# Scratch placement for the setup phase of a two-layer fused GNN kernel with hand-written semaphores

A Trainium2 kernel in raw Bass, reviewed for correctness before it was run.

## The reference

~~~python
import numpy as np
import jax
import jax.numpy as jnp
def _softmax(x, axis=-1):
    return jax.nn.softmax(x, axis=axis)
def _gelu(x):
    return jax.nn.gelu(x, approximate=True)
def _silu(x):
    return jax.nn.silu(x)
def _sigmoid(x):
    return jax.nn.sigmoid(x)
def _layernorm(x, axis=-1, eps=1e-05):
    m = jnp.mean(x, axis=axis, keepdims=True)
    v = jnp.var(x, axis=axis, keepdims=True)
    return (x - m) / jnp.sqrt(v + eps)
def _scatter_add(tgt, idx, src, axis=0):
    return tgt.at[idx].add(src)
def _segment_sum(src, seg, n):
    return jax.ops.segment_sum(src, seg, n)
kernel_name = 'mk_gnn_resnorm_d2_gnn_r8_7e9587'
def setup_inputs(seed: int=0):
    np.random.seed(seed)
    _w = jnp.asarray
    def _rec_inputs():
        import jax
        import jax.numpy as jnp
        _gk = jax.random.key(seed)
        x = -0.0001006 + 1 * jax.random.normal(jax.random.fold_in(_gk, 1), (12500, 96), jnp.float32)
        _s = jax.random.randint(jax.random.fold_in(_gk, 2), (100000,), 0, 12500, jnp.int32)
        _d = jax.random.randint(jax.random.fold_in(_gk, 3), (100000,), 0, 12500, jnp.int32)
        _loop = jnp.arange(12500, dtype=jnp.int32)
        src = jnp.concatenate([_s, _d, _loop])
        dst = jnp.concatenate([_d, _s, _loop])
        _o = jnp.argsort(dst, stable=True)
        src = src[_o]
        dst = dst[_o]
        edge_attr_96 = 5.93493e-05 + 1.00006 * jax.random.normal(jax.random.fold_in(_gk, 12), (212500, 96), jnp.float32)
        return (x, src, dst, edge_attr_96)
    x, src, dst, edge_attr_96 = _rec_inputs()
    def _L0_gnn_setup():
        import jax, jax.numpy as jnp
        import numpy as np
        EPS = 1e-07
        BETA = 1.0
        key = jax.random.key(seed)
        k1, k2, k3, k4 = jax.random.split(key, 4)
        N, E, D_IN, D_OUT = (6250, 100000, 96, 96)
        feat = jax.random.normal(k1, (N, D_IN), dtype=jnp.float32)
        src = jax.random.randint(k2, (E,), 0, N, dtype=jnp.int32)
        dst = jax.random.randint(k3, (E,), 0, N, dtype=jnp.int32)
        W = jax.random.normal(k4, (D_IN, D_OUT), dtype=jnp.float32) / np.sqrt(D_IN)
        b = jnp.zeros((D_OUT,), dtype=jnp.float32)
        return {'feat': feat, 'src': src, 'dst': dst, 'W': W, 'b': b}
    _L0_gnn_all = _L0_gnn_setup()
    _L0_gnn_in = {k: v for k, v in _L0_gnn_all.items() if k in ('W', 'b')}
    del _L0_gnn_all
    def _L1_gnn_setup():
        import jax, jax.numpy as jnp
        import numpy as np
        N_NODES = 6250
        N_EDGES = 100000
        IN_DIM = 96
        NUM_HEADS = 8
        HEAD_DIM = IN_DIM // NUM_HEADS
        key = jax.random.key(seed)
        ks = jax.random.split(key, 11)
        s = 1.0 / np.sqrt(IN_DIM)
        return {'x': jax.random.normal(ks[0], (N_NODES, IN_DIM), dtype=jnp.float32), 'edge_index': jax.random.randint(ks[1], (2, N_EDGES), 0, N_NODES, dtype=jnp.int64), 'edge_attr': jax.random.normal(ks[2], (N_EDGES, IN_DIM), dtype=jnp.float32), 'Wq': jax.random.normal(ks[3], (IN_DIM, IN_DIM), dtype=jnp.float32) * s, 'bq': jax.random.normal(ks[4], (IN_DIM,), dtype=jnp.float32) * s, 'Wk': jax.random.normal(ks[5], (IN_DIM, IN_DIM), dtype=jnp.float32) * s, 'bk': jax.random.normal(ks[6], (IN_DIM,), dtype=jnp.float32) * s, 'We': jax.random.normal(ks[7], (IN_DIM, IN_DIM), dtype=jnp.float32) * s, 'be': jax.random.normal(ks[8], (IN_DIM,), dtype=jnp.float32) * s, 'Wv': jax.random.normal(ks[9], (IN_DIM, IN_DIM), dtype=jnp.float32) * s, 'bv': jax.random.normal(ks[10], (IN_DIM,), dtype=jnp.float32) * s}
    _L1_gnn_all = _L1_gnn_setup()
    _L1_gnn_in = {k: v for k, v in _L1_gnn_all.items() if k in ('Wq', 'bq', 'Wk', 'bk', 'We', 'be', 'Wv', 'bv')}
    del _L1_gnn_all
    return {'x': x, 'src': src, 'dst': dst, 'edge_attr_96': edge_attr_96, 'L0_gnn_W': _L0_gnn_in['W'], 'L0_gnn_b': _L0_gnn_in['b'], 'L1_gnn_Wq': _L1_gnn_in['Wq'], 'L1_gnn_bq': _L1_gnn_in['bq'], 'L1_gnn_Wk': _L1_gnn_in['Wk'], 'L1_gnn_bk': _L1_gnn_in['bk'], 'L1_gnn_We': _L1_gnn_in['We'], 'L1_gnn_be': _L1_gnn_in['be'], 'L1_gnn_Wv': _L1_gnn_in['Wv'], 'L1_gnn_bv': _L1_gnn_in['bv']}
def reference(x, src, dst, edge_attr_96, L0_gnn_W, L0_gnn_b, L1_gnn_Wq, L1_gnn_bq, L1_gnn_Wk, L1_gnn_bk, L1_gnn_We, L1_gnn_be, L1_gnn_Wv, L1_gnn_bv):
    import jax
    import jax.numpy as jnp
    def _L0_gnn_ref(feat, src, dst, W, b):
        import jax, jax.numpy as jnp
        import numpy as np
        EPS = 1e-07
        BETA = 1.0
        N = feat.shape[0]
        m = jax.nn.relu(feat[src]) + EPS
        logits = BETA * m
        seg_max = jax.ops.segment_max(logits, dst, num_segments=N)
        ex = jnp.exp(logits - seg_max[dst])
        denom = jax.ops.segment_sum(ex, dst, num_segments=N)
        a = ex / denom[dst]
        msg = jax.ops.segment_sum(a * m, dst, num_segments=N)
        feats = feat + msg
        return feats @ W + b
    def _L1_gnn_ref(x, edge_index, edge_attr, Wq, bq, Wk, bk, We, be, Wv, bv):
        import jax, jax.numpy as jnp
        import numpy as np
        N_NODES = 6250
        N_EDGES = 100000
        IN_DIM = 96
        NUM_HEADS = 8
        HEAD_DIM = IN_DIM // NUM_HEADS
        N = x.shape[0]
        H, D = (NUM_HEADS, HEAD_DIM)
        Q_h = (x @ Wq + bq).reshape(N, H, D)
        K_h = (x @ Wk + bk).reshape(N, H, D)
        V_h = (x @ Wv + bv).reshape(N, H, D)
        E = (edge_attr @ We + be).reshape(-1, H, D)
        src_idx = edge_index[0]
        dst_idx = edge_index[1]
        src = K_h[src_idx]
        dest = Q_h[dst_idx]
        score = src * dest / jnp.sqrt(jnp.asarray(D, x.dtype))
        score = score * E
        score = jnp.exp(jnp.clip(score.sum(-1, keepdims=True), -5.0, 5.0))
        msg = V_h[src_idx] * score
        wV = jax.ops.segment_sum(msg, dst_idx, num_segments=N)
        Z = jax.ops.segment_sum(score, dst_idx, num_segments=N)
        h_out = wV / (Z + 1e-06)
        return h_out.reshape(N, H * D)
    edge_index = jnp.stack([src, dst])
    x = _layernorm(x + _L0_gnn_ref(x, src, dst, L0_gnn_W, L0_gnn_b), axis=-1)
    x = _layernorm(x + _L1_gnn_ref(x, edge_index, edge_attr_96, L1_gnn_Wq, L1_gnn_bq, L1_gnn_Wk, L1_gnn_bk, L1_gnn_We, L1_gnn_be, L1_gnn_Wv, L1_gnn_bv), axis=-1)
    return x
_drawn_inputs = setup_inputs
def setup_inputs(seed=0):
    import zlib
    import numpy as np
    out = dict(_drawn_inputs(seed))
    spreads = {'L0_gnn_b': (0.0, 0.1)}
    factors = {}
    for name, (base, spread) in spreads.items():
        noise = np.random.default_rng([zlib.crc32(name.encode()), seed]).standard_normal(out[name].shape)
        drawn = base * np.exp(spread * noise) if base else spread * noise
        out[name] = jnp.asarray(drawn.astype(out[name].dtype))
    for name, factor in factors.items():
        out[name] = (out[name] * factor).astype(out[name].dtype)
    return out
~~~

## The kernel before

This version failed with a data race:

~~~text
RaceCondition: Single-core race (core 0)
WRITE(sums) without proper synchronization with prior op READ(sums) which is DVE instruction #2, but this WRITE is only synchronized with DVE instructions through #0.
Prior Instruction I-1642 : DVE TensorCopy wait:S[s_dve]>=1 out=[dt.float32@onehot_set:[[2048, 128], [1, 1661]]] in=[dt.int32@sums_set+14480:[[18816, 128], [1, 1661]]]  update:S[s_dve]++1
Current Instruction I-452 :  PL TensorScalarPtr wait:S[s_xin5]>=16 out=[dt.float32@sums_set+13536:[[18816, 128], [192, 14], [1, 96]]] in=[dt.float32@xs_set+6720:[[9408, 128], [1, 1344]], 0, 0.0000001] op0=AluOpType.max reverse0=False op1=AluOpType.add reverse1=False apply_transpose=False is_tensor_scalar_addr=False is_scalar_tensor_tensor=False is_tensor_tensor_scan=False negate_second_output=False  update:S[s_m]++1
~~~

~~~python
from contextlib import ExitStack
import concourse.bass as bass
from concourse import mybir
from concourse.alu_op_type import AluOpType as ALU
FP32 = mybir.dt.float32
I32 = mybir.dt.int32
U16 = mybir.dt.uint16
BF16 = mybir.dt.bfloat16
ACT = mybir.ActivationFunctionType
AX = mybir.AxisListType
DVE_ENGINE = mybir.EngineType.DVE
PE_ENGINE = mybir.EngineType.PE
SP_ENGINE = mybir.EngineType.SP
P = 128
NODES, EDGES, D, HEADS = 12500, 212500, 96, 8
HD = D // HEADS
NT = -(-NODES // P)
ET = -(-EDGES // P)
LAST_ROWS = NODES - (NT - 1) * P
G = 4
RING = 4
BODY = G * RING
TURNS = -(-(ET + NT - 1) // BODY)
SCOLS = -(-((TURNS + 1) * BODY) // P)
STEPS = SCOLS * P
W0 = 2 * D
W1 = D + HEADS
C = 7
CHUNKS = NT // C
BLOCKS = 7
BT = NT // BLOCKS
TINY = 1e-37
EPS_MSG, EPS_LN, EPS_Z, CLIP = 1e-7, 1e-5, 1e-6, 5.0
def build(nc, x, ids, dst_last, edge_t, w0, wqkv, we, out):
    ctx = ExitStack()
    with ctx:
        def sb(name, shape, dt=FP32):
            return ctx.enter_context(nc.sbuf_tensor(name, shape, dt))
        def ps(name, shape, dt=FP32):
            return ctx.enter_context(nc.psum_tensor(name, shape, dt))
        def sem(name):
            return ctx.enter_context(nc.semaphore(name))
        table0 = nc.dram_tensor("table0", (NT * P, W0), FP32, kind="Internal").ap()
        table1 = nc.dram_tensor("table1", (NT * P, 2 * D), FP32, kind="Internal").ap()
        steps_dram = nc.dram_tensor("steps_dram", (4, STEPS), I32, kind="Internal").ap()
        xs = sb("xs", [P, NT, D])
        sums = sb("sums", [P, NT * W0])
        qs = sb("qs", [P, NT * D])
        rows = sb("rows", [P, RING, G, W0])
        onehot = sb("onehot", [P, RING, G, P])
        score = sb("score", [P, G, HEADS])
        idx = sb("idx", [P, RING, G], I32)
        src_t = sb("src_t", [P, STEPS], U16)
        rel_t = sb("rel_t", [P, STEPS], BF16)
        step_tab = sb("step_tab", [4, STEPS], I32)
        iota_n = sb("iota_n", [P, P])
        ident = sb("ident", [P, P])
        w0_sb = sb("w0_sb", [D + 1, D])
        wqkv_sb = sb("wqkv_sb", [D + 1, 3 * D])
        we_sb = sb("we_sb", [D + 1, D])
        xt = sb("xt", [D + 1, 2, C * P])
        ys = sb("ys", [P, 2, C, D])
        bn = sb("bn", [P, C, 6])
        mv = sb("mv", [P, C, 2])
        std = sb("std", [P, C])
        scale = sb("scale", [P, 2, C, 2])
        zr = sb("zr", [P, 2, C, HEADS])
        xmax = sb("xmax", [P, BLOCKS])
        gmax = sb("gmax", [P, 3])
        used = [0]
        def carve(home, shape, dt=FP32, parts=P):
            n = 1
            for c in shape:
                n *= c
            t = home[0:parts, used[0]:used[0] + n]
            used[0] += n
            if dt != FP32:
                t = t.bitcast(dt)
            if len(shape) == 2:
                t = t.rearrange("p (a b) -> p a b", b=shape[1])
            if len(shape) == 3:
                t = t.rearrange("p (a b c) -> p a b c", b=shape[1], c=shape[2])
            return t
        ids_g = carve(qs, [SCOLS, 2 * P], I32)
        rel_s = carve(qs, [SCOLS, P])
        src_s = carve(qs, [SCOLS, P])
        hit = carve(qs, [ET])
        small = carve(qs, [5, SCOLS])
        pack = carve(qs, [4, SCOLS])
        pack_i = carve(qs, [P], I32, 4 * SCOLS)
        step_i = carve(qs, [SCOLS], I32)
        iota_p = carve(qs, [P], I32)
        iota_s = carve(qs, [SCOLS], I32)
        assert used[0] <= NT * D
        last_i = rows[:, :, :, :].rearrange("p a b c -> p (a b c)")[:, 0:ET].bitcast(I32)
        end_step = onehot[:, :, :, :].rearrange("p a b c -> p (a b c)")[:, 0:ET]
        used[0] = NT * W1
        ea = carve(sums, [RING, G, P], parts=D + 1)
        onehot_t = carve(sums, [2, G, P])
        vals = carve(sums, [2, G, W1])
        prod = carve(sums, [G, D])
        iota_e = carve(sums, [ET], I32)
        assert used[0] <= NT * W0
        sums0 = sums[:, :].rearrange("p (k c) -> p k c", c=W0)
        sums1 = sums[:, 0:NT * W1].rearrange("p (k c) -> p k c", c=W1)
        kv_ring = rows[:, :, :, :].rearrange("p a b c -> p (a b c)")[:, 0:2 * C * 2 * D].rearrange(
            "p (a k c) -> p a k c", a=2, c=2 * D)
        feat = onehot[:, :, :, :].rearrange("p a b c -> p (a b c)")[:, 0:2 * C * D].rearrange(
            "p (a k c) -> p a k c", a=2, c=D)
        banks = ps("banks", [P, 8, 512])
        flat = banks[:, :, :].rearrange("p a b -> p (a b)")
        ps_sum0 = [banks[:, 2 * b:2 * b + 2, :].rearrange("p a (c d) -> p a c d", d=256) for b in range(2)]
        ps_tr = flat[0:D, 0:C * P]
        ps_qn = banks[:, 0:2, :]
        ps_h = banks[:, 2:4, :]
        ps_kv = banks[:, 4:8, :]
        ps_e = [banks[:, b, 0:G * D] for b in range(2)]
        ps_q = [banks[:, 2 + b, 0:G * D] for b in range(2)]
        ps_t = banks[:, 4, :].rearrange("p (a b) -> p a b", b=P)
        ps_sum1 = [banks[:, 5 + b, 0:G * W1].rearrange("p (a b) -> p a b", b=W1) for b in range(2)]
        ps_misc = banks[:, 7, :]
        s_last = sem("s_last")
        s_x = [sem(f"s_xin{b}") for b in range(BLOCKS)]
        s_w = sem("s_w")
        s_iota = sem("s_iota")
        s_dve = sem("s_dve")
        s_step = sem("s_step")
        s_ids = sem("s_ids")
        s_tin = sem("s_tin")
        s_tps = sem("s_tps")
        s_tcp = sem("s_tcp")
        s_pack = sem("s_pack")
        s_tab = sem("s_tab")
        s_gm = sem("s_gm")
        s_gall = sem("s_gall")
        s_gneg = sem("s_gneg")
        s_m = sem("s_m")
        s_exp0 = sem("s_exp0")
        s_t0 = sem("s_t0")
        s_t0w = [sem(f"s_t0w{b}") for b in range(BLOCKS)]
        s_slot = sem("s_slot")
        s_rows = [sem(f"s_rows{r}") for r in range(RING)]
        s_hot = sem("s_hot")
        s_sum = sem("s_sum")
        s_add = sem("s_add")
        s_fch = sem("s_fch")
        s_feat = sem("s_feat")
        s_ftr = sem("s_ftr")
        s_ft = sem("s_ft")
        s_h = sem("s_h")
        s_y = sem("s_y")
        s_bn = sem("s_bn")
        s_ag = sem("s_ag")
        s_var = sem("s_var")
        s_std = sem("s_std")
        s_rec = sem("s_rec")
        s_scale = sem("s_scale")
        s_x1 = sem("s_x1")
        s_xcp = sem("s_xcp")
        s_ytr = sem("s_ytr")
        s_yt = sem("s_yt")
        s_qkv = sem("s_qkv")
        s_qcp = sem("s_qcp")
        s_kvcp = sem("s_kvcp")
        s_kvw = [sem(f"s_kvw{r}") for r in range(2)]
        s_zero = sem("s_zero")
        s_ones = sem("s_ones")
        s_slot1 = sem("s_slot1")
        s_rows1 = [sem(f"s_rows1_{r}") for r in range(RING)]
        s_ea = [sem(f"s_ea{r}") for r in range(RING)]
        s_hot1 = sem("s_hot1")
        s_tr = sem("s_tr")
        s_trc = sem("s_trc")
        s_eu = sem("s_eu")
        s_qe = sem("s_qe")
        s_mid = sem("s_mid")
        s_clip = sem("s_clip")
        s_exp1 = sem("s_exp1")
        s_vals = sem("s_vals")
        s_sum1 = sem("s_sum1")
        s_add1 = sem("s_add1")
        s_zch = sem("s_zch")
        s_out1 = sem("s_out1")
        s_y1 = sem("s_y1")
        s_bn1 = sem("s_bn1")
        s_ag1 = sem("s_ag1")
        s_var1 = sem("s_var1")
        s_std1 = sem("s_std1")
        s_rec1 = sem("s_rec1")
        s_scale1 = sem("s_scale1")
        s_y2 = sem("s_y2")
        s_out = [sem(f"s_stored{b}") for b in range(2)]
        nodes = "(k p) c -> p k c"
        why = "the step table is clamped to the tiles when it is made"
        def step_values(engine, row, at, top):
            return nc.values_load_multi_w_load_instructions(
                step_tab[row:row + 1, bass.ds(at, G)], engines=[engine], min_val=0, max_val=top,
                skip_runtime_bounds_check_because=why)[1]
        def chunk_loop(engine, part):
            part(0, 0, 0, True, 0)
            part(1, 1, 0, True, 1)
            with engine.Fori(0, (CHUNKS - 2) // 2) as i:
                for b in range(2):
                    part(i * 2 + (2 + b), b, i + 1, True, 2)
            part(CHUNKS, 0, CHUNKS // 2, False, 2)
            part(CHUNKS + 1, 1, CHUNKS // 2, False, 3)
        block = ctx.enter_context(nc.Block())
        @block.sync
        def _(sp):
            sp.dma_start(last_i, dst_last.to_broadcast([P, ET])).then_inc(s_last, 16)
            for b in range(BLOCKS):
                sp.dma_start(xs[:, b * BT:(b + 1) * BT, :],
                             x[b * BT * P:(b + 1) * BT * P].rearrange(nodes, p=P)).then_inc(s_x[b], 16)
            sp.dma_start(w0_sb[:, :], w0).then_inc(s_w, 16)
            sp.dma_start(wqkv_sb[:, :], wqkv).then_inc(s_w, 16)
            sp.dma_start(we_sb[:, :], we).then_inc(s_w, 16)
            for b in range(BLOCKS):
                sp.wait_ge(s_t0, b + 1)
                sp.dma_start(table0[b * BT * P:(b + 1) * BT * P].rearrange(nodes, p=P),
                             sums0[:, b * BT:(b + 1) * BT]).then_inc(s_t0w[b], 16)
            sp.wait_ge(s_pack, 1)
            sp.dma_start(steps_dram.rearrange("q (j s) -> (q j) s", s=P), pack_i).then_inc(s_tab, 16)
            sp.wait_ge(s_tab, 16)
            sp.dma_start(step_tab[:, :], steps_dram).then_inc(s_tab, 16)
            with sp.Fori(0, CHUNKS // 2) as i:
                for b in range(2):
                    sp.wait_ge(s_kvcp, i * 2 + (b + 1))
                    sp.dma_start(table1[bass.ds(i * (2 * C * P) + b * C * P, C * P)].rearrange(nodes, p=P),
                                 kv_ring[:, b]).then_inc(s_kvw[b], 16)
            def load_edges(at, r):
                for u, tile in enumerate(step_values(SP_ENGINE, 3, at, ET - 1)):
                    sp.dma_start(ea[0:D, r, u, :],
                                 edge_t[bass.ds(tile, 1)].rearrange("a c e -> (a c) e")).then_inc(s_ea[r], 16)
            sp.wait_ge(s_ones, 1)
            for r in range(RING):
                load_edges(r * G, r)
            with sp.Fori(0, TURNS) as i:
                for r in range(RING):
                    sp.wait_ge(s_eu, i * RING + (r + 1))
                    load_edges(i * BODY + (BODY + r * G), r)
            for r in range(RING):
                sp.wait_ge(s_ea[r], 16 * G * (TURNS + 1))
            with sp.Fori(0, CHUNKS // 2 - 1) as i:
                for b in range(2):
                    sp.wait_ge(s_y2, i * 2 + (b + 1))
                    sp.dma_start(out[bass.ds(i * (2 * C * P) + b * C * P, C * P)].rearrange(nodes, p=P),
                                 ys[:, b]).then_inc(s_out[b], 16)
            at = (CHUNKS - 2) * C * P
            sp.wait_ge(s_y2, CHUNKS - 1)
            sp.dma_start(out[at:at + C * P].rearrange(nodes, p=P), ys[:, 0]).then_inc(s_out[0], 16)
            sp.wait_ge(s_y2, CHUNKS)
            sp.dma_start(out[at + C * P:(NT - 1) * P].rearrange(nodes, p=P), ys[:, 1, 0:C - 1]).then_inc(s_out[1], 16)
            sp.dma_start(out[(NT - 1) * P:NODES], ys[0:LAST_ROWS, 1, C - 1]).then_inc(s_out[1], 16)
            sp.wait_ge(s_out[0], 16 * CHUNKS // 2)
            sp.wait_ge(s_out[1], 16 * (CHUNKS // 2 + 1))
        @block.gpsimd
        def _(pool):
            pool.iota(iota_e, pattern=[[1, ET]], base=0, channel_multiplier=0).then_inc(s_iota, 1)
            pool.iota(iota_p, pattern=[[1, P]], base=0, channel_multiplier=0).then_inc(s_iota, 1)
            pool.iota(iota_s, pattern=[[P, SCOLS]], base=0, channel_multiplier=1).then_inc(s_iota, 1)
            pool.wait_ge(s_iota, 3)
            pool.memset(xt[D:D + 1, :, :], 1.0).then_inc(s_iota, 1)
            pool.wait_ge(s_iota, 4)
            pool.memset(ident[:, :], 1.0).then_inc(s_iota, 1)
            pool.wait_ge(s_iota, 5)
            pool.affine_select(out=ident[:, :], in_=ident[:, :], compare_op=ALU.is_equal, fill=0.0,
                               base=0, pattern=[[-1, P]], channel_multiplier=1).then_inc(s_iota, 1)
            def messages(b):
                pool.wait_ge(s_x[b], 16)
                pool.tensor_scalar(sums0[:, b * BT:(b + 1) * BT, D:W0], xs[:, b * BT:(b + 1) * BT], 0.0, EPS_MSG,
                                   ALU.max, ALU.add).then_inc(s_m, 1)
            for b in range(BLOCKS):
                messages(b)
            pool.wait_ge(s_gm, 1)
            pool.partition_all_reduce(gmax[:, 1:2], gmax[:, 0:1], P, bass.bass_isa.ReduceOp.max).then_inc(s_gall, 1)
            pool.wait_ge(s_step, 1)
            for j in range(SCOLS):
                pool.indirect_dma_start(out=ids_g[:, j, :], out_offset=None, in_=ids,
                                        in_offset=bass.IndirectOffsetOnAxis(ap=step_i[:, j:j + 1], axis=0)
                                        ).then_inc(s_ids, 16)
            for b in range(BLOCKS):
                pool.wait_ge(s_t0w[b], 16)
            with pool.Fori(0, TURNS) as i:
                for r in range(RING):
                    pool.wait_ge(s_slot, i * RING + (r + 1))
                    pool.nop(nofuse=True)
                    for u in range(G):
                        pool.indirect_dma_start(out=rows[:, r, u, :], out_offset=None, in_=table0,
                                                in_offset=bass.IndirectOffsetOnAxis(ap=idx[:, r, u:u + 1], axis=0)
                                                ).then_inc(s_rows[r], 16)
            def keep(c, b):
                pool.wait_ge(s_x1, c + 1)
                pool.nop(nofuse=True)
                pool.tensor_copy(xs[:, bass.ds(c * C, C), :], ys[:, b]).then_inc(s_xcp, 1)
            with pool.Fori(0, CHUNKS // 2 - 1) as i:
                for b in range(2):
                    keep(i * 2 + b, b)
            pool.wait_ge(s_feat, CHUNKS)
            pool.memset(sums[:, 0:NT * W1], 0.0).then_inc(s_zero, 1)
            pool.memset(ea[D:D + 1, :, :, :], 1.0).then_inc(s_ones, 1)
            for b in range(2):
                pool.wait_ge(s_x1, CHUNKS - 1 + b)
                pool.tensor_copy(xs[:, (CHUNKS - 2 + b) * C:(CHUNKS - 1 + b) * C, :], ys[:, b]).then_inc(s_xcp, 1)
            for b in range(2):
                pool.wait_ge(s_kvw[b], 16 * (CHUNKS // 2))
            with pool.Fori(0, TURNS) as i:
                for r in range(RING):
                    pool.wait_ge(s_slot1, i * RING + (r + 1))
                    pool.nop(nofuse=True)
                    for u in range(G):
                        pool.indirect_dma_start(out=rows[:, r, u, :], out_offset=None, in_=table1,
                                                in_offset=bass.IndirectOffsetOnAxis(ap=idx[:, r, u:u + 1], axis=0)
                                                ).then_inc(s_rows1[r], 16)
            with pool.Fori(0, CHUNKS // 2) as i:
                for b in range(2):
                    pool.wait_ge(s_out1, i * 2 + (b + 1))
                    pool.nop(nofuse=True)
                    pool.tensor_tensor(ys[:, b], ys[:, b], xs[:, bass.ds(i * (2 * C) + b * C, C), :],
                                       ALU.add).then_inc(s_y1, 1)
        @block.tensor
        def _(pe):
            pe.wait_ge(s_iota, 6)
            for c in range(2 * SCOLS // 4 + 1):
                if c < 2 * SCOLS // 4:
                    pe.wait_ge(s_tin, 1 + (4 * c >= SCOLS))
                    if c:
                        pe.wait_ge(s_tcp, c)
                    for u in range(4):
                        n = 4 * c + u
                        m = rel_s[:, n, :] if n < SCOLS else src_s[:, n - SCOLS, :]
                        last = nc.tensor.transpose(ps_misc[:, u * P:(u + 1) * P], m, ident[:, :])
                    last.then_inc(s_tps, 1)
                else:
                    pe.wait_ge(s_tcp, c)
                    nc.tensor.transpose(ps_misc[0:4 * SCOLS, 0:P], pack[:, :, :].rearrange("p q j -> p (q j)"),
                                        ident[:, :]).then_inc(s_tps, 1)
            with pe.Fori(0, TURNS) as i:
                for r in range(RING):
                    pe.wait_ge(s_hot, i * RING + (r + 1))
                    pe.wait_ge(s_rows[r], i * (16 * G) + 16 * G)
                    for u in range(G):
                        last = nc.tensor.matmul(ps_sum0[r % 2][:, u // 2, u % 2, 0:W0], onehot[:, r, u, :],
                                                rows[:, r, u, :], start=True, stop=True)
                    last.then_inc(s_sum, 1)
            def products(c, b, half, enters, behind):
                if enters:
                    pe.wait_ge(s_feat, c + 1)
                    if behind >= 2:
                        pe.wait_ge(s_qcp, c - 1)
                    for u in range(C):
                        last = nc.tensor.transpose(ps_tr[:, u * P:(u + 1) * P], feat[:, b, u, :], ident[:, :])
                    last.then_inc(s_ftr, 1)
                    pe.wait_ge(s_ft, c + 1)
                    if behind >= 1:
                        pe.wait_ge(s_y, c)
                    for u in range(C):
                        last = nc.tensor.matmul(ps_h[:, u // 4, (u % 4) * D:(u % 4 + 1) * D],
                                                xt[:, 0, u * P:(u + 1) * P], w0_sb[:, :], start=True, stop=True)
                    last.then_inc(s_h, 1)
                if behind in (1, 2):
                    pe.wait_ge(s_x1, c)
                    if not enters:
                        pe.wait_ge(s_qcp, c - 1)
                    for u in range(C):
                        last = nc.tensor.transpose(ps_tr[:, u * P:(u + 1) * P], ys[:, 1 - b, u, :], ident[:, :])
                    last.then_inc(s_ytr, 1)
                    pe.wait_ge(s_yt, c)
                    if behind >= 2:
                        pe.wait_ge(s_kvcp, c - 1)
                    for u in range(C):
                        node = xt[:, 1, u * P:(u + 1) * P]
                        nc.tensor.matmul(ps_qn[:, u // 4, (u % 4) * D:(u % 4 + 1) * D], node, wqkv_sb[:, 0:D],
                                         start=True, stop=True)
                        last = nc.tensor.matmul(ps_kv[:, u // 2, (u % 2) * 2 * D:(u % 2 + 1) * 2 * D], node,
                                                wqkv_sb[:, D:3 * D], start=True, stop=True)
                    last.then_inc(s_qkv, 1)
            pe.wait_ge(s_w, 48)
            chunk_loop(pe, products)
            def scores_ahead(at, r, n, turn):
                pe.wait_ge(s_hot1, n)
                for u in range(G):
                    last = nc.tensor.transpose(ps_t[:, u, :], onehot[:, r, u, :], ident[:, :])
                last.then_inc(s_tr, 1)
                pe.wait_ge(s_ea[r], turn)
                for u in range(G):
                    last = nc.tensor.matmul(ps_e[r % 2][:, u * D:(u + 1) * D], ea[:, r, u, :], we_sb[:, :],
                                            start=True, stop=True)
                last.then_inc(s_eu, 1)
                offs = step_values(PE_ENGINE, 2, at, (NT - 1) * D)
                pe.wait_ge(s_trc, n)
                for u in range(G):
                    last = nc.tensor.matmul(ps_q[r % 2][:, u * D:(u + 1) * D], onehot_t[:, r % 2, u, :],
                                            qs[:, bass.ds(offs[u], D)], start=True, stop=True)
                last.then_inc(s_qe, 1)
            def sum_values(r, n):
                pe.wait_ge(s_vals, n)
                for u in range(G):
                    last = nc.tensor.matmul(ps_sum1[r % 2][:, u, :], onehot[:, r, u, :], vals[:, r % 2, u, :],
                                            start=True, stop=True)
                last.then_inc(s_sum1, 1)
            pe.wait_ge(s_tab, 32)
            pe.wait_ge(s_ones, 1)
            scores_ahead(0, 0, 1, 16 * G)
            for r in range(RING):
                if r:
                    sum_values(r - 1, r)
                scores_ahead((r + 1) * G, (r + 1) % RING, r + 2, 16 * G * (1 + (r == RING - 1)))
            with pe.Fori(1, TURNS) as i:
                for r in range(RING):
                    sum_values((r - 1) % RING, i * RING + r)
                    scores_ahead(i * BODY + (r + 1) * G, (r + 1) % RING, i * RING + (r + 2),
                                 i * (16 * G) + 16 * G * (1 + (r == RING - 1)))
            sum_values(RING - 1, TURNS * RING)
        @block.scalar
        def _(act):
            act.wait_ge(s_gneg, 1)
            for b in range(BLOCKS):
                act.wait_ge(s_m, b + 1)
                nc.scalar.activation(sums0[:, b * BT:(b + 1) * BT, 0:D], sums0[:, b * BT:(b + 1) * BT, D:W0],
                                     ACT.Exp, bias=gmax[:, 2:3]).then_inc(s_exp0, 1)
            def chunk(c, b, half, enters, behind):
                if behind in (1, 2):
                    act.wait_ge(s_var, c)
                    nc.scalar.activation(std[:, :], mv[:, :, 1], ACT.Sqrt).then_inc(s_std, 1)
                if enters:
                    act.wait_ge(s_ftr, c + 1)
                    nc.scalar.copy(xt[0:D, 0, :], ps_tr).then_inc(s_ft, 1)
                if behind in (1, 2):
                    act.wait_ge(s_scale, c)
                    for u in range(C):
                        y = ys[:, 1 - b, u, :]
                        last = nc.scalar.activation(y, y, ACT.Identity, bias=scale[:, 1 - b, u, 1:2],
                                                    scale=scale[:, 1 - b, u, 0:1])
                    last.then_inc(s_x1, 1)
                    act.wait_ge(s_ytr, c)
                    nc.scalar.copy(xt[0:D, 1, :], ps_tr).then_inc(s_yt, 1)
                    act.wait_ge(s_qkv, c)
                    kv = kv_ring[:, 1 - b]
                    if behind == 2:
                        act.wait_ge(s_kvw[b], half * 16)
                    nc.scalar.copy(kv[:, 0:6, :].rearrange("p (a k) c -> p a (k c)", a=3), ps_kv[:, 0:3, 0:4 * D])
                    nc.scalar.copy(kv[:, 6, :], ps_kv[:, 3, 0:2 * D]).then_inc(s_kvcp, 1)
            chunk_loop(act, chunk)
            def copy_onehot(b, n):
                act.wait_ge(s_tr, n)
                nc.scalar.copy(onehot_t[:, b, :, :], ps_t[:, :, :]).then_inc(s_trc, 1)
            copy_onehot(0, 1)
            with act.Fori(0, TURNS) as i:
                for r in range(RING):
                    copy_onehot((r + 1) % 2, i * RING + (r + 2))
                    act.wait_ge(s_clip, i * RING + (r + 1))
                    nc.scalar.activation(vals[:, r % 2, :, D:W1], score[:, :, :], ACT.Exp).then_inc(s_exp1, 1)
            def norm(c, b):
                act.wait_ge(s_var1, c + 1)
                nc.scalar.activation(std[:, :], mv[:, :, 1], ACT.Sqrt).then_inc(s_std1, 1)
                act.wait_ge(s_scale1, c + 1)
                for u in range(C):
                    y = ys[:, b, u, :]
                    last = nc.scalar.activation(y, y, ACT.Identity, bias=scale[:, b, u, 1:2], scale=scale[:, b, u, 0:1])
                last.then_inc(s_y2, 1)
            with act.Fori(0, CHUNKS // 2) as i:
                for b in range(2):
                    norm(i * 2 + b, b)
        @block.vector
        def _(dve):
            chain = [0]
            def link(ins):
                chain[0] += 1
                ins.then_inc(s_dve, 1)
                dve.wait_ge(s_dve, chain[0])
            V = nc.vector
            cnt, kf, pen, kc = small[:, 0, :], small[:, 1, :], small[:, 2, :], small[:, 3, :]
            stepf = small[:, 4, :]
            dve.wait_ge(s_last, 16)
            dve.wait_ge(s_iota, 6)
            link(V.tensor_scalar(last_i, last_i, 7, None, ALU.logical_shift_right))
            link(V.tensor_copy(end_step, iota_e))
            link(V.tensor_tensor(end_step, end_step, last_i, ALU.add))
            V.tensor_copy(iota_n[:, :], iota_p)
            link(V.tensor_copy(stepf, iota_s))
            def count_ended(j):
                link(V.tensor_scalar(hit, end_step, stepf[:, j:j + 1], None, ALU.is_lt, ALU.add,
                                     accum_out=cnt[:, j:j + 1]))
            for j in range(4):
                count_ended(j)
            for b in range(BLOCKS):
                dve.wait_ge(s_x[b], 16)
                last = V.tensor_reduce(xmax[:, b:b + 1], xs[:, b * BT:(b + 1) * BT, :], AX.XY, ALU.max)
                if b == 3:
                    for j in range(4, 7):
                        count_ended(j)
            link(last)
            V.tensor_reduce(gmax[:, 0:1], xmax[:, :], AX.X, ALU.max).then_inc(s_gm, 1)
            for j in range(7, 10):
                count_ended(j)
            dve.wait_ge(s_gall, 1)
            link(V.tensor_scalar(gmax[:, 1:2], gmax[:, 1:2], 0.0, EPS_MSG, ALU.max, ALU.add))
            V.tensor_scalar(gmax[:, 2:3], gmax[:, 1:2], -1.0, None, ALU.mult).then_inc(s_gneg, 1)
            for j in range(10, SCOLS):
                count_ended(j)
            link(V.tensor_tensor(kf, stepf, cnt, ALU.subtract))
            link(V.tensor_scalar(pen, cnt, float(ET), 1.0e6, ALU.is_ge, ALU.mult))
            link(V.tensor_scalar(pack[:, 3, :], cnt, float(ET - 1), None, ALU.min))
            V.tensor_copy(step_i, pack[:, 3, :]).then_inc(s_step, 1)
            link(V.tensor_scalar(kc, kf, float(NT - 1), None, ALU.min))
            V.tensor_scalar(pack[:, 0, :], kc, float(W0), None, ALU.mult)
            V.tensor_scalar(pack[:, 1, :], kc, float(W1), None, ALU.mult)
            V.tensor_scalar(pack[:, 2, :], kc, float(D), None, ALU.mult)
            link(V.tensor_scalar(kf, kf, float(P), None, ALU.mult))
            link(V.tensor_tensor(kf, kf, pen, ALU.add))
            for b in range(BLOCKS):
                dve.wait_ge(s_exp0, b + 1)
                t = sums0[:, b * BT:(b + 1) * BT]
                V.tensor_tensor(t[:, :, D:W0], t[:, :, D:W0], t[:, :, 0:D], ALU.mult).then_inc(s_t0, 1)
            dve.wait_ge(s_ids, 16 * SCOLS)
            for j in range(SCOLS):
                last = V.tensor_scalar(rel_s[:, j, :], ids_g[:, j, P:2 * P], kf[:, j:j + 1], None, ALU.subtract)
            last.then_inc(s_tin, 1)
            V.tensor_copy(src_s, ids_g[:, :, 0:P]).then_inc(s_tin, 1)
            for c in range(2 * SCOLS // 4):
                dve.wait_ge(s_tps, c + 1)
                for half in range(2):
                    n = 4 * c + 2 * half
                    t = rel_t if n < SCOLS else src_t
                    at = (n if n < SCOLS else n - SCOLS) * P
                    last = V.tensor_copy(t[:, at:at + 2 * P], ps_misc[:, half * 2 * P:(half + 1) * 2 * P])
                last.then_inc(s_tcp, 1)
            dve.wait_ge(s_tps, 2 * SCOLS // 4 + 1)
            V.tensor_copy(pack_i, ps_misc[0:4 * SCOLS, 0:P]).then_inc(s_pack, 1)
            def fill_slot(at, r, s):
                V.tensor_copy(idx[:, r, :], src_t[:, bass.ds(at, G)] if not isinstance(at, int) else src_t[:, at:at + G]
                              ).then_inc(s, 1)
            def make_onehot(at, r, u, n, s):
                rel = rel_t[:, bass.ds(at, n)] if not isinstance(at, int) else rel_t[:, at:at + n]
                ins = V.tensor_tensor(onehot[:, r, u:u + n, :], iota_n[:, :].unsqueeze(1).to_broadcast([P, n, P]),
                                      rel.unsqueeze(2).to_broadcast([P, n, P]), ALU.is_equal)
                if s is not None:
                    ins.then_inc(s, 1)
            for r in range(RING):
                fill_slot(r * G, r, s_slot)
            for r in range(2):
                make_onehot(r * G, r, 0, G, s_hot)
            for b in range(BLOCKS):
                dve.wait_ge(s_t0w[b], 16)
                last = V.memset(sums0[:, b * BT:(b + 1) * BT], 0.0)
            last.then_inc(s_add, 1)
            dve.wait_ge(s_tab, 32)
            with dve.Fori(0, TURNS) as i:
                for r in range(RING):
                    offs = step_values(DVE_ENGINE, 0, i * BODY + r * G, (NT - 1) * W0)
                    dve.wait_ge(s_sum, i * RING + (r + 1))
                    fill_slot(i * BODY + (BODY + r * G), r, s_slot)
                    for u in range(G):
                        dve.wait_ge(s_add, i * BODY + (r * G + u + 1))
                        acc = sums[:, bass.ds(offs[u], W0)]
                        V.tensor_tensor(acc, acc, ps_sum0[r % 2][:, u // 2, u % 2, 0:W0], ALU.add).then_inc(s_add, 1)
                        make_onehot(i * BODY + ((r + 2) * G + u), (r + 2) % RING, u, 1, s_hot if u == G - 1 else None)
            dve.wait_ge(s_add, TURNS * BODY + 1)
            def statistics(b, c, s_in, s_bn, s_ag, s_var):
                def stats():
                    dve.wait_ge(s_in, c)
                    for u in range(C):
                        last = V.bn_stats(bn[:, u, :], ys[:, b, u, :])
                    last.then_inc(s_bn, 1)
                def aggregate():
                    dve.wait_ge(s_bn, c)
                    dve.nop(nofuse=True)
                    for u in range(C):
                        last = V.bn_aggr(mv[:, u, :], bn[:, u, :])
                    last.then_inc(s_ag, 1)
                def variance():
                    dve.wait_ge(s_ag, c)
                    V.tensor_scalar(mv[:, :, 1], mv[:, :, 1], EPS_LN, None, ALU.add).then_inc(s_var, 1)
                return stats, aggregate, variance
            def scales(b, c, s_std, s_rec, s_scale):
                dve.wait_ge(s_std, c)
                V.reciprocal(scale[:, b, :, 0], std[:, :]).then_inc(s_rec, 1)
                dve.wait_ge(s_rec, c)
                V.scalar_tensor_tensor(out=scale[:, b, :, 1], in0=mv[:, :, 0], scalar=-1.0, in1=scale[:, b, :, 0],
                                       op0=ALU.mult, op1=ALU.mult).then_inc(s_scale, 1)
            def nothing():
                pass
            def chunk(c, b, half, enters, behind):
                if behind >= 2:
                    dve.wait_ge(s_qkv, c - 1)
                    at = (c - 2) * (C * D)
                    q = ((lambda lo, n: qs[:, at + lo:at + lo + n]) if isinstance(c, int) else
                         (lambda lo, n: qs[:, bass.ds(at + lo, n)]))
                    V.tensor_scalar(q(0, 4 * D), ps_qn[:, 0, 0:4 * D], float(HD) ** -0.5, None, ALU.mult)
                    V.tensor_scalar(q(4 * D, 3 * D), ps_qn[:, 1, 0:3 * D], float(HD) ** -0.5, None,
                                    ALU.mult).then_inc(s_qcp, 1)
                stats = aggregate = variance = nothing
                if behind in (1, 2):
                    dve.wait_ge(s_h, c)
                    if behind == 2:
                        dve.wait_ge(s_xcp, c - 1)
                    at = c - 1
                    for lo, hi in ((0, 4), (4, C)):
                        last = V.tensor_tensor(ys[:, 1 - b, lo:hi, :], tiles(xs, at * C + lo, hi - lo),
                                               ps_h[:, lo // 4, 0:(hi - lo) * D].rearrange("p (a b) -> p a b", b=D),
                                               ALU.add)
                    last.then_inc(s_y, 1)
                    stats, aggregate, variance = statistics(1 - b, c, s_y, s_bn, s_ag, s_var)
                f = feat[:, b]
                if enters:
                    n = c * 3
                    t = tiles(sums0, c * C, C)
                    V.tensor_scalar(f, t[:, :, 0:D], TINY, None, ALU.max).then_inc(s_fch, 1)
                stats()
                if enters:
                    dve.wait_ge(s_fch, n + 1)
                    V.reciprocal(f, f).then_inc(s_fch, 1)
                aggregate()
                if enters:
                    dve.wait_ge(s_fch, n + 2)
                    V.tensor_tensor(f, f, t[:, :, D:W0], ALU.mult).then_inc(s_fch, 1)
                variance()
                if enters:
                    dve.wait_ge(s_fch, n + 3)
                    V.tensor_tensor(f, f, tiles(xs, c * C, C), ALU.add).then_inc(s_feat, 1)
                if behind in (1, 2):
                    scales(1 - b, c, s_std, s_rec, s_scale)
            def tiles(t, k, n):
                return t[:, k:k + n, :] if isinstance(k, int) else t[:, bass.ds(k, n), :]
            chunk_loop(dve, chunk)
            V.memset(zr[:, :, :, :], 0.0).then_inc(s_add1, 1)
            dve.wait_ge(s_zero, 1)
            def add_sums(at, r, n, done):
                offs = step_values(DVE_ENGINE, 1, at, (NT - 1) * W1)
                def add(u):
                    if u == 0:
                        dve.wait_ge(s_sum1, n)
                    dve.wait_ge(s_add1, done + (u + 1))
                    acc = sums[:, bass.ds(offs[u], W1)]
                    V.tensor_tensor(acc, acc, ps_sum1[r % 2][:, u, :], ALU.add).then_inc(s_add1, 1)
                return add
            def group(at, r, n, turn, before, mid):
                add = before or (lambda u: None)
                dve.wait_ge(s_rows1[r], turn)
                dve.wait_ge(s_qe, n)
                V.tensor_tensor(prod[:, :, :], rows[:, r, :, 0:D], ps_q[r % 2].rearrange("p (a b) -> p a b", b=D),
                                ALU.mult).then_inc(s_mid, 1)
                add(0)
                dve.wait_ge(s_mid, mid + 1)
                V.tensor_tensor(prod[:, :, :], prod[:, :, :], ps_e[r % 2].rearrange("p (a b) -> p a b", b=D),
                                ALU.mult).then_inc(s_mid, 1)
                add(1)
                dve.wait_ge(s_mid, mid + 2)
                V.tensor_reduce(score[:, :, :], prod[:, :, :].rearrange("p a (h d) -> p (a h) d", d=HD), AX.X,
                                ALU.add).then_inc(s_mid, 1)
                add(2)
                dve.wait_ge(s_mid, mid + 3)
                V.tensor_scalar(score[:, :, :], score[:, :, :], -CLIP, CLIP, ALU.max, ALU.min).then_inc(s_clip, 1)
                add(3)
                make_onehot(at + 2 * G, (r + 2) % RING, 0, G, s_hot1)
                dve.wait_ge(s_exp1, n)
                V.tensor_tensor(vals[:, r % 2, :, 0:D].rearrange("p a (h d) -> p a h d", d=HD),
                                rows[:, r, :, D:2 * D].rearrange("p a (h d) -> p a h d", d=HD),
                                vals[:, r % 2, :, D:W1].unsqueeze(3).to_broadcast([P, G, HEADS, HD]),
                                ALU.mult).then_inc(s_vals, 1)
                fill_slot(at + BODY, r, s_slot1)
            for r in range(RING):
                fill_slot(r * G, r, s_slot1)
            for r in range(2):
                make_onehot(r * G, r, 0, G, s_hot1)
            for r in range(RING):
                group(r * G, r, r + 1, 16 * G, add_sums((r - 1) * G, r - 1, r, (r - 1) * G) if r else None, 3 * r)
            with dve.Fori(1, TURNS) as i:
                for r in range(RING):
                    group(i * BODY + r * G, r, i * RING + (r + 1), i * (16 * G) + 16 * G,
                          add_sums(i * BODY + (r - 1) * G, (r - 1) % RING, i * RING + r, i * BODY + (r - 1) * G),
                          i * (3 * RING) + 3 * r)
            add = add_sums(TURNS * BODY - G, RING - 1, TURNS * RING, TURNS * BODY - G)
            for u in range(G):
                add(u)
            dve.wait_ge(s_add1, TURNS * BODY + 1)
            def end_chunk(c, b, half, enters, behind):
                stats = aggregate = variance = nothing
                if behind in (1, 2):
                    stats, aggregate, variance = statistics(1 - b, c, s_y1, s_bn1, s_ag1, s_var1)
                if enters:
                    t = tiles(sums1, c * C, C)
                    n = c * 2
                    V.tensor_scalar(zr[:, b], t[:, :, D:W1], EPS_Z, None, ALU.add).then_inc(s_zch, 1)
                stats()
                if enters:
                    dve.wait_ge(s_zch, n + 1)
                    V.reciprocal(zr[:, b], zr[:, b]).then_inc(s_zch, 1)
                aggregate()
                if enters:
                    dve.wait_ge(s_zch, n + 2)
                    if behind == 2:
                        dve.wait_ge(s_out[b], half * 16)
                    V.tensor_tensor(ys[:, b].rearrange("p k (h d) -> p k h d", d=HD),
                                    t[:, :, 0:D].rearrange("p k (h d) -> p k h d", d=HD),
                                    zr[:, b].unsqueeze(3).to_broadcast([P, C, HEADS, HD]), ALU.mult).then_inc(s_out1, 1)
                variance()
                if behind in (1, 2):
                    scales(1 - b, c, s_std1, s_rec1, s_scale1)
            chunk_loop(dve, end_chunk)
def kernel(x, src, dst, edge_attr_96, L0_gnn_W, L0_gnn_b, L1_gnn_Wq, L1_gnn_bq, L1_gnn_Wk, L1_gnn_bk,
           L1_gnn_We, L1_gnn_be, L1_gnn_Wv, L1_gnn_bv):
    import numpy as np
    import concourse.bacc as bacc
    from concourse.bass_utils import run_bass_kernel_spmd
    x, src, dst, edge, w0, b0, wq, bq, wk, bk, we, be, wv, bv = (
        np.asarray(a) for a in (x, src, dst, edge_attr_96, L0_gnn_W, L0_gnn_b, L1_gnn_Wq, L1_gnn_bq, L1_gnn_Wk,
                                L1_gnn_bk, L1_gnn_We, L1_gnn_be, L1_gnn_Wv, L1_gnn_bv))
    x_pad = np.concatenate([x, np.zeros((NT * P - NODES, D), x.dtype)])
    src = np.concatenate([src, np.zeros(ET * P - EDGES, src.dtype)]).reshape(ET, P)
    dst = np.concatenate([dst, np.full(ET * P - EDGES, NT * P - 1, dst.dtype)]).reshape(ET, P)
    edge = np.concatenate([edge, np.zeros((ET * P - EDGES, D), edge.dtype)])
    arrays = {
        "in_x": x_pad,
        "in_ids": np.concatenate([src, dst], axis=1),
        "in_dst_last": dst[:, P - 1].reshape(1, ET),
        "in_edge_t": edge.reshape(ET, P, D).transpose(0, 2, 1),
        "in_w0": np.concatenate([w0, b0[None]]),
        "in_wqkv": np.concatenate([np.concatenate([wq, wk, wv], axis=1), np.concatenate([bq, bk, bv])[None]]),
        "in_we": np.concatenate([we, be[None]]),
    }
    arrays = {k: np.ascontiguousarray(v) for k, v in arrays.items()}
    nc = bacc.Bacc("TRN2", target_bir_lowering=False, num_devices=1)
    aps = [nc.dram_tensor(k, v.shape, mybir.dt.from_np(v.dtype), kind="ExternalInput").ap()
           for k, v in arrays.items()]
    out = nc.dram_tensor("out", (NODES, D), FP32, kind="ExternalOutput").ap()
    build(nc, *aps, out)
    return run_bass_kernel_spmd(nc, [arrays], core_ids=[0]).results[0]["out"]
~~~

## The change

The change moves the int32 ramp `iota_e` out of the upper part of `sums` and lays it over `hit`, the scratch row in `qs` that the step counting fills later. GpSimd writes the ramp, VectorE converts it once into `end_step`, and only then does VectorE start to use `hit` as an output. The message writes that GpSimd makes into `sums` therefore no longer meet a pending read of the ramp, and no extra semaphore or SBUF space is needed.

~~~diff
--- before.py
+++ after.py
@@ -84,8 +84,9 @@
         ids_g = carve(qs, [SCOLS, 2 * P], I32)
         rel_s = carve(qs, [SCOLS, P])
         src_s = carve(qs, [SCOLS, P])
         hit = carve(qs, [ET])
+        iota_e = hit.bitcast(I32)
         small = carve(qs, [5, SCOLS])
         pack = carve(qs, [4, SCOLS])
         pack_i = carve(qs, [P], I32, 4 * SCOLS)
         step_i = carve(qs, [SCOLS], I32)
@@ -98,9 +99,8 @@
         ea = carve(sums, [RING, G, P], parts=D + 1)
         onehot_t = carve(sums, [2, G, P])
         vals = carve(sums, [2, G, W1])
         prod = carve(sums, [G, D])
-        iota_e = carve(sums, [ET], I32)
         assert used[0] <= NT * W0
         sums0 = sums[:, :].rearrange("p (k c) -> p k c", c=W0)
         sums1 = sums[:, 0:NT * W1].rearrange("p (k c) -> p k c", c=W1)
         kv_ring = rows[:, :, :, :].rearrange("p a b c -> p (a b c)")[:, 0:2 * C * 2 * D].rearrange(
~~~

## The check

The check is the build for the chip, then a run in the instruction-level simulator with its race detector on. The run must end, and the outputs must be finite and agree with the reference within bounds. The ways it can end:

A. it passes
B. a data race: two accesses to the same memory (SBUF, PSUM or DRAM) that nothing orders, a PSUM bank conflict among them
C. a semaphore race: a wait that different increments can meet, or an increment or clear that is not ordered with a wait and can change what the wait sees
D. deadlock or hang: instructions wait on each other for ever, whether the build finds the cycle, the simulator stops, or the run times out
E. NaN or inf turns up in an output or on the way
F. wrong values: finite, but they differ from the reference by more than the check allows
G. a read of memory that was never written or still holds another tile's data, or an access out of bounds
H. the build refuses the kernel: no space, an operand or instruction that the hardware rules do not allow, or a check of the builder such as low-precision accumulation
I. the chip stops the program with an error

## The review, before the run

**The changed buffer.** `iota_e = hit.bitcast(I32)` has 1661 words, the size that `carve(qs, [ET])` gives. GpSimd writes it first, and VectorE reads it after `dve.wait_ge(s_iota, 6)`. The read is `link(V.tensor_copy(end_step, iota_e))`, so it has completed before the first `count_ended` writes `hit`. The `qs` carve still ends at 9239 of 9408 words. The `sums` carve now ends at 14480 of 18816. `messages(b)` no longer overlaps any reader, so the reported race is closed. The bitcast is the one that `carve` already uses.

**Setup, checked safe.**
- PE at c=3 transposes `src_s` after waiting only `s_tin >= 1`. It also waits `s_tcp >= 3`, which VectorE raises after the `src_s` copy.
- `step_tab` is read by VectorE and PE after `s_tab >= 32`. SP gets the same order through `s_ones`.
- `rel_t` is bf16, but integers up to 256 are exact, so the compare with 0..127 is exact.

**Layer 0, checked safe.** There are 110 turns of 16 steps.
- `s_add` starts at 1 and every add waits on its predecessor.
- A refill of `idx` or `rows` follows `s_sum`, which follows the full `s_rows[r]`.
- A PSUM pair is rewritten after `s_hot` of group n+2, which VectorE raises after its last add of group n.
- The largest step index is 1775, below 1792.

**Chunk pipeline, 14 chunks.**
- `ps_tr` and `ps_qn` share banks 0-1 and are ordered by `s_qcp`, `s_ft` and `s_yt`.
- `ps_h` is guarded by `s_y`.
- `kv_ring` looks guarded by the wrong semaphore, `s_kvw[b]`. Part c waits for the store of chunk c-2 and part c-1 waited for c-3, so the reuse is ordered.
- GpSimd produces `s_xcp` 13 after `s_feat` 14 and `s_x1` 13, so VectorE's wait in part 14 ends.

**Handover from the chunk pipeline to layer 1, least trusted.** `ps_kv = banks[:, 4:8, :]` and `ps_t = banks[:, 4, :]` share bank 4.

In part 14 PE writes chunk 13 into `ps_kv` and raises `s_qkv` to 14. ScalarE waits for that and for `s_kvw[0] >= 112`. It then reads banks 4-6 with `nc.scalar.copy(kv[:, 0:6, :]..., ps_kv[:, 0:3, 0:4 * D])` and raises `s_kvcp` to 14 after the second copy.

PE's last wait on that semaphore is `pe.wait_ge(s_kvcp, c - 1)` at c=14, which is 13. Part 15 has `behind` 3, so `products` does nothing there.

PE then runs `pe.wait_ge(s_tab, 32)`, `pe.wait_ge(s_ones, 1)` and `pe.wait_ge(s_hot1, n)` with n=1, and transposes group 0 into `ps_t`. What each of these knows of ScalarE:
- `s_ones` comes from GpSimd before its waits on `s_x1` 13 and 14.
- `s_hot1` comes from VectorE, whose last news is `s_qkv` 14 and `s_zero`. Through PE that reaches ScalarE only up to `s_yt` 14, the instruction just before the kv copies.
- SP does wait for `s_kvcp` 14 before loading edges, but PE's `pe.wait_ge(s_ea[r], turn)` stands after the transposes.

So nothing orders PE's write of bank 4 after ScalarE's read of columns 0:384 of that bank. The window is real: ScalarE may still be waiting for a store, while VectorE needs only two q copies, a small memset, four index fills and a one-hot. The Trainium skill's PSUM page says two engines on one bank and quadrant at once collide. A detector that follows semaphore order flags the pair whichever runs first.

**Layer 1 afterwards.** `ps_sum1` in banks 5-6 is written only after `s_vals`, which is ordered behind ScalarE's later work. `ps_e`, `ps_q`, `vals`, `onehot_t` and `ea` are ordered by `s_vals`, `s_tr`, `s_sum1` and `s_eu`. `s_hot1` reaches 442 against a need of 441, and `s_ea` gets 111 loads per slot. The output stores count to 112 and 128.

**Numerics.** The global-max shift cancels in the softmax. `TINY` keeps the reciprocal at 1e37, times a zero sum. Padded rows keep variance from the bias.

Chances: A 0.08, B 0.84, C 0.02, D 0.02, E 0.01, F 0.01, G 0.01, H 0.01, I 0.00

Forecast: B

## The result

The version failed with a data race.

~~~text
RaceCondition: Serialization hazard (Pool instruction with Q7 core 6 writing SBUF partitions 96-111 then Pool instruction with Q7 core 0 writing SBUF partitions 96-111): the earlier instruction is Pool instruction #1807 and engine Pool is only synchronized with Pool instructions through #1806 when the current instruction issues; two Q7 cores both reading, or both writing, the same 16 SBUF partitions at the same time can corrupt data and hang the Pool engine (seen on trn2 hardware). Make the Pool engine wait for the earlier instruction's completion before it issues the current one.
Earlier instruction:
I-616 :  PL Memset wait:S[s_feat]>=14 out=[dt.float32@sums_set:[[18816, 128], [1, 10192]]] mode=Const constant=0  update:S[s_zero]++1
Current instruction:
I-617 :  PL Memset out=[dt.float32@sums_set+1816528:[[18816, 1], [1, 2048]]] mode=Const constant=1065353216  update:S[s_ones]++1
~~~

## The repair

A later version passed the same check. Against the failing version:

~~~diff
--- before.py
+++ after.py
@@ -297,7 +297,9 @@
                     keep(i * 2 + b, b)
             pool.wait_ge(s_feat, CHUNKS)
             pool.memset(sums[:, 0:NT * W1], 0.0).then_inc(s_zero, 1)
+            pool.wait_ge(s_zero, 1)
             pool.memset(ea[D:D + 1, :, :, :], 1.0).then_inc(s_ones, 1)
+            pool.wait_ge(s_ones, 1)
             for b in range(2):
                 pool.wait_ge(s_x1, CHUNKS - 1 + b)
                 pool.tensor_copy(xs[:, (CHUNKS - 2 + b) * C:(CHUNKS - 1 + b) * C, :], ys[:, b]).then_inc(s_xcp, 1)
@@ -400,6 +402,8 @@
                 last.then_inc(s_sum1, 1)
             pe.wait_ge(s_tab, 32)
             pe.wait_ge(s_ones, 1)
+            pe.wait_ge(s_kvcp, CHUNKS)
+            pe.wait_ge(s_qcp, CHUNKS)
             scores_ahead(0, 0, 1, 16 * G)
             for r in range(RING):
                 if r:
~~~

## Which parts matter

Each of these was run through the same check:

- only the part of the repair at lines 300 to 301 (from `pool.memset(ea[D:D + 1, :, :, :], 1.0).then_inc(s_ones, 1)`) of the failing version: failed with a data race ("PsumBankConflict: PSUM bank conflict (core 0): PE WRITE(banks) and the earlier Activation READ(banks) both use PSUM bank 4, partitions 0-31, and nothing orders them: the earlier instruction is Activation instruction #174 and engine PE is only synchronized with Activation instructions through #173. Two engines may not access one 2048-byte PSUM bank within the same 32-partition quadrant at the same time, reads included and whether or not their bytes overlap (here partitions 0-127 on Activation and 0-127 on PE): the bank is one single-ported RAM per partiti")
- only the part of the repair at lines 403 to 403 (from `scores_ahead(0, 0, 1, 16 * G)`) of the failing version: failed with a data race, as before

## Why

The version held at least two faults, and neither lies in the changed lines. Moving `iota_e` onto `hit` removed the race on `sums` reported before. The check then got further and stopped at an older pair of GpSimd instructions:

`pool.memset(sums[:, 0:NT * W1], 0.0).then_inc(s_zero, 1)`
`pool.memset(ea[D:D + 1, :, :, :], 1.0).then_inc(s_ones, 1)`

Their bytes do not overlap. The first covers words 0 to 10191 of every partition, since `NT * W1` is 98 × 104 = 10192. The second starts at 1816528 = 96 × 18816 + 10192, so it writes 2048 words of partition 96 just past the first.

The hazard is between Q7 cores. By the message, the full-height memset has core 6 writing partitions 96-111, while the memset that starts at partition 96 has core 0 writing that same group. Nothing between the two lines waits for the first, so Pool is "only synchronized with Pool instructions through #1806" and the earlier memset is #1807.

`pool.wait_ge(s_zero, 1)` makes Pool wait for the first memset's completion. `pool.wait_ge(s_ones, 1)` does the same between the one-partition memset and the 128-partition `tensor_copy` into `xs` that follows. The wait on `s_x1` there says nothing about `s_ones`. These two waits were run together only, so the need for the second follows from the same rule but was not shown separately.

With these two waits alone, the check fails on PSUM bank 4 between ScalarE and TensorE. `ps_kv` is banks 4 to 7 and `ps_t` is bank 4. Number instructions from one, as the earlier report does when it calls the second VectorE instruction #2. ScalarE issues:
- 7 `Exp`;
- 1 copy in part 0;
- 12 instructions in each of parts 1 to 13, which ends at #164;
- in part 14, the `Sqrt` (#165), seven `Identity` (#166 to #172), the `s_yt` copy (#173) and the first `kv` copy (#174).

The first `kv` copy reads banks 4 to 6. TensorE knows the `s_yt` copy through `pe.wait_ge(s_yt, c)`, but its last wait on `s_kvcp` asks only for 13. That matches "Activation instruction #174" and "only synchronized with Activation instructions through #173". The part of the message printed does not name the TensorE instruction. By program order TensorE's first write of bank 4 after the `ps_kv` matmuls that this copy reads is the transpose into `ps_t` in `scores_ahead(0, 0, 1, 16 * G)`.

`pe.wait_ge(s_kvcp, CHUNKS)` asks for 14. The second `kv` copy, later in the same queue, raises it, so both copies are covered.

`pe.wait_ge(s_qcp, CHUNKS)` guards banks 0 and 1, where `ps_e` reuses `ps_qn`. VectorE raises `s_hot1` after those copies in its own order and TensorE already waits for that, so this line looks redundant. No run separates the two TensorE waits.

The TensorE part alone failed as before, and the Pool part alone reached the bank conflict, so both parts are needed. Each wait is on a semaphore raised at the completion of the instruction concerned or of a later one in the same queue, so it orders the accesses rather than hides them.

## On a chip

It can fail there, where the accesses overlap in time. For the Pool pair, the tool message says such writes can corrupt data and hang the engine and were seen on trn2 hardware. For bank 4, the Trainium skill's "PSUM — Partial Sum Buffer" says a TensorE write meeting a ScalarE read in one bank and quadrant raises a collision error (status 1004) and mostly gives the reader wrong data; no chip run of this kernel is shown.

## The review in hindsight

The letter was right, and the fault named is real. The step that decided it was the comparison of `pe.wait_ge(s_kvcp, c - 1)`, 13 at its last use, with the 14 increments, together with "Through PE that reaches ScalarE only up to `s_yt` 14". The run with only the Pool waits confirmed it to the ScalarE instruction.

The fault reported first was missed. The review passed the spot with "`s_ones` comes from GpSimd before its waits on `s_x1` 13 and 14" and used it only to judge what TensorE knows. It never asked what orders one Pool instruction after the one before it, as if disjoint bytes in one queue needed nothing.

The code gave a clue. In the setup, `pool.wait_ge(s_iota, 3)` and `pool.wait_ge(s_iota, 4)` stand on both sides of `pool.memset(xt[D:D + 1, :, :], 1.0)`, although its neighbours touch other buffers. The later memset of `ea[D:D + 1, :, :, :]` has the same one-row shape at partition 96 and no such wait. The core mapping itself, core 0 for an access starting at partition 96, is stated only by the tool message.

## What to carry to other kernels

When a repair removes one reported race, re-read the whole kernel: the check stops at its first finding, and here two older faults stood behind it. Where one phase hands PSUM banks to the next, compare the last wait on each evacuation semaphore with its final count; a wait for c - 1 inside a pipeline does not itself order the last evacuation, so look for what else does.
